# A change to a kernel

A Trainium2 kernel in raw Bass. Each change is traced through the code before it is run; then its result is given, and at the end why.

## The inputs

From the reference program:

~~~python
kernel_name = 'mk_conv_seq_d4_conv_nhwc512_r4_6b8c22'
~~~

The reference program's inputs, by name, type and shape:

~~~text
x: float32 [8, 16, 16, 128]
L0_conv_gn_gamma: float32 [128]
L0_conv_gn_beta: float32 [128]
L0_conv_wq: float32 [128, 128]
L0_conv_bq: float32 [128]
L0_conv_wk: float32 [128, 128]
L0_conv_bk: float32 [128]
L0_conv_wv: float32 [128, 128]
L0_conv_bv: float32 [128]
L1_conv_Wq: float32 [128, 16]
L1_conv_bq: float32 [16]
L1_conv_Wk: float32 [128, 16]
L1_conv_bk: float32 [16]
L1_conv_Wv: float32 [128, 128]
L1_conv_bv: float32 [128]
L1_conv_gamma: float32 [1]
L2_conv_Wb: float32 [128, 16]
L2_conv_Wc: float32 [128, 16]
L2_conv_Wd: float32 [128, 128]
L2_conv_gamma: float32 [1]
L3_conv_w_q: float32 [128, 128]
L3_conv_b_q: float32 [128]
L3_conv_w_k: float32 [128, 128]
L3_conv_b_k: float32 [128]
L3_conv_w_v: float32 [128, 128]
L3_conv_b_v: float32 [128]
L3_conv_w_o: float32 [128, 128]
L3_conv_b_o: float32 [128]
~~~

## The kernel

This version passes the check below.

~~~python
import numpy as np
import concourse.bass as bass
from concourse import mybir
from contextlib import ExitStack
IMAGES, SIDE, C = 8, 16, 128
TOK = SIDE * SIDE
TILES = TOK // 128
GROUPS = 16
GN_EPS = 1e-3
DQK = C // 8
HEADS, DH = 8, 16
PSIDE = SIDE // 2
PTOK = PSIDE * PSIDE
HKEY = PTOK // HEADS
KEYS = HKEY * HEADS
STRIPS, STRIP = 4, 32
HALVES = HEADS // STRIPS
HTOK = TOK // HEADS
PAIRS = HEADS // 2
BANKS = 8
MASK_ROWS = STRIP // SIDE + 1
HALF = IMAGES // 2
BIG = float(2 ** 100)
def constants():
    n = np.full(PSIDE, 3.0)
    n[-1] = 2.0
    f = {"ident": np.eye(128), "group_avg": np.kron(np.eye(GROUPS), np.full((C // GROUPS,) * 2, 0.5 * GROUPS / C)),
         "inv_count": np.broadcast_to((1.0 / np.outer(n, n)).reshape(1, PTOK), (128, PTOK))}
    left, right = np.zeros((128, 128)), np.zeros((128, TILES * STRIP))
    rows = np.kron(np.eye(STRIP // SIDE), np.ones((1, SIDE)))
    left[:MASK_ROWS - 1], left[MASK_ROWS - 1] = np.tile(rows, STRIPS), 1.0
    right[:MASK_ROWS - 1], right[MASK_ROWS - 1] = np.tile(rows, TILES) * BIG, -BIG
    b = {"mask_left": left, "mask_right": right}
    return {k: v.astype(np.float32) for k, v in f.items()}, {k: v.astype(np.float32) for k, v in b.items()}
def arrange(i):
    def column(v):
        out = np.zeros((128, 1), np.float32)
        out[:v.shape[0], 0] = v
        return out
    def everywhere(v):
        return np.broadcast_to(v.reshape(1, -1), (128, v.size))
    def strips(w):
        out = np.zeros((w.shape[0], HEADS, STRIP), np.float32)
        out[:, :, 0:DH] = w.reshape(-1, HEADS, DH)
        return out.reshape(w.shape[0], HALVES * 128)
    def pair(k, v):
        both = np.stack([k.reshape(-1, HEADS, DH), v.reshape(-1, HEADS, DH)], axis=2)
        return np.repeat(both[:, :, None], STRIPS, axis=2)
    def strip(w):
        return np.concatenate([w, np.zeros((w.shape[0], STRIP - w.shape[1]), np.float32)], axis=1)
    bq3 = strips(i["L3_conv_b_q"].reshape(1, C)).reshape(HALVES, 128)
    bkv3 = pair(i["L3_conv_b_k"], i["L3_conv_b_v"]).reshape(HEADS, 128).T
    return [
        {"w0q": i["L0_conv_wq"], "w0k": i["L0_conv_wk"], "w0v": i["L0_conv_wv"],
         "gn_gamma": column(i["L0_conv_gn_gamma"]), "gn_beta": column(i["L0_conv_gn_beta"]),
         "bq0": column(i["L0_conv_bq"]), "bk0": column(i["L0_conv_bk"]), "bv0": column(i["L0_conv_bv"]),
         "bq1": column(i["L1_conv_bq"]), "bk1": column(i["L1_conv_bk"]), "bv1": column(i["L1_conv_bv"]),
         "gamma1": everywhere(i["L1_conv_gamma"]), "gamma2": everywhere(i["L2_conv_gamma"]), "bq3": bq3.T},
        {"w1q": strip(i["L1_conv_Wq"]), "w1k": strip(i["L1_conv_Wk"]), "w1v": i["L1_conv_Wv"],
         "w2q": strip(i["L2_conv_Wb"]), "w2k": strip(i["L2_conv_Wc"]), "w2v": i["L2_conv_Wd"]},
        {"w3q": strips(i["L3_conv_w_q"]), "w3o": i["L3_conv_w_o"], "bo3": column(i["L3_conv_b_o"]), "bkv3": bkv3,
         "w3kv": pair(i["L3_conv_w_k"], i["L3_conv_w_v"]).reshape(128, HEADS * 128)},
    ]
def build(nc, x, packs, out):
    f32, bf16 = mybir.dt.float32, mybir.dt.bfloat16
    ALU, ACT, AX = mybir.AluOpType, mybir.ActivationFunctionType, mybir.AxisListType
    x_v = x.rearrange("b (t a) w c -> (a w) b t c", t=TILES)
    out_v = out.rearrange("b (t a) w c -> b (a w) t c", t=TILES)
    ctx = ExitStack()
    with ctx:
        def sb(name, shape, dt=f32):
            return ctx.enter_context(nc.sbuf_tensor(name, shape, dt))
        def sem(name):
            return ctx.enter_context(nc.semaphore(name))
        CONST_F, CONST_B, W0, W12, W3 = range(5)
        packed = [sb(f"packed{n}", [128, ap.shape[1]], bf16 if n == CONST_B else f32) for n, (ap, _) in enumerate(packs)]
        part = {name: packed[n][:, a:b] for n, (_, where) in enumerate(packs) for name, (a, b) in where.items()}
        ident, group_avg, inv_count = part["ident"], part["group_avg"], part["inv_count"]
        mask_l, mask_r = part["mask_left"][0:MASK_ROWS, :], part["mask_right"][0:MASK_ROWS, :]
        x_all = sb("x_all", [128, IMAGES, TILES, C])
        x_in = [x_all[:, g] for g in range(IMAGES)]
        xT = [sb(f"xT{g}", [128, TOK]) for g in range(IMAGES)]
        qT = [sb(f"qT{g}", [128, 2, TOK]) for g in range(IMAGES)]
        v = [sb(f"v{g}", [128, TILES, C]) for g in range(IMAGES)]
        prob = [sb(f"prob{g}", [128, TILES, 512]) for g in range(IMAGES)]
        probT = [sb(f"probT{g}", [128, TILES, 512]) for g in range(IMAGES)]
        negmax = [sb(f"negmax{g}", [128, TILES, HEADS]) for g in range(IMAGES)]
        total = [sb(f"total{g}", [128, TILES]) for g in range(IMAGES)]
        inv = [sb(f"inv{g}", [128, TILES, HEADS]) for g in range(IMAGES)]
        stats = sb("stats", [128, IMAGES, 2, 3])
        means = sb("means", [128, IMAGES])
        spread = sb("spread", [128, IMAGES, 2])
        scale_gn, shift_gn = sb("scale_gn", [128, IMAGES]), sb("shift_gn", [128, IMAGES])
        var_gn, neg_half = sb("var_gn", [128, IMAGES]), sb("neg_half", [128, HALF])
        warm, warm_up = sb("warm", [128, 1]), sb("warm_up", [128, TOK], bf16)
        poolT = [sb(f"poolT{i}", [128, 2, PSIDE, PSIDE]) for i in range(IMAGES // 2)]
        kdiag = [sb(f"kdiag{i}", [128, STRIPS, 2 * HEADS * KEYS]) for i in range(IMAGES // 2)]
        vdiag = [sb(f"vdiag{i}", [128, 2 * HEADS, 2, DH]) for i in range(IMAGES // 2)]
        windows = [probT[g][:, 1, 0:TOK].rearrange("p (t q) -> p t q", t=TILES) for g in range(IMAGES)]
        poolW = [prob[g][:, 0, 0:SIDE * PSIDE].rearrange("p (h w) -> p h w", w=PSIDE) for g in range(IMAGES)]
        oT, y, xb = [qT[g][:, 0, :] for g in range(IMAGES)], x_in, [qT[g][:, 1, :] for g in range(IMAGES)]
        bank = [ctx.enter_context(nc.psum_tensor(f"bank{b}", [128, 512], f32)) for b in range(BANKS)]
        steps = [("norm", 0, 0), ("qk", 0, 4), ("v", 0, 3), ("scores", 0, 3), ("scale", 0, 2), ("probT", 0, 3), ("o", 0, 6)]
        steps += [("qk", 1, 1), ("v", 1, 1), ("scores", 1, 2), ("turn", 1, 2), ("o", 1, 2)]
        steps += [("qk", 2, 1), ("v", 2, 1), ("scores", 2, 3), ("scale", 2, 2), ("probT", 2, 2), ("o", 2, 2)]
        steps += [("pool", 3, 1), ("kv", 3, 3), ("q", 3, 3), ("vd", 3, 1), ("scores3", 3, 1), ("share3", 3, 2), ("probT3", 3, 2),
                  ("xb", 3, 1), ("pv", 3, 1), ("x", 3, 2), ("y", 3, 6)]
        due, start = [], 0
        for n, (kind, layer, distance) in enumerate(steps):
            start += distance
            for g in range(IMAGES):
                if kind not in ("kv", "vd") and (kind, layer) not in (("qk", 1), ("qk", 2)):
                    due.append((start + g, -n, kind, layer, g))
                elif g % 2:
                    due.append((start + g, -n, kind, layer, g - 1))
        sequence = [task[2:] for task in sorted(due)]
        sequence.insert(sequence.index(("qk", 1, 0)), ("setup", 1, 0))
        sequence.insert(sequence.index(("qk", 0, 1)), ("group var", 0, HALF))
        order = [("xT", 0, 0), ("xT", 0, 2)]
        order += [("xT", 0, 4), ("group mean", 0, 0), ("xT", 0, 6), ("group var", 0, 0)]
        order += [("group mean", 0, HALF)]
        parts_of = {"kv": ("kv0", "kv1"), "scores3": ("scores0", "scores1"), "probT3": ("probT0", "probT1"),
                    "norm": (), "scale": (), "turn": (), "pool": (), "setup": (), "xb": (), "share3": ()}
        for step, layer, g in sequence:
            order += [(kind, layer, g) for kind in parts_of.get(step, (step,))]
        place = {tile: n for n, tile in enumerate(order)}
        filled = [sem(f"filled{b}") for b in range(BANKS)]
        drained = [sem(f"drained{b}") for b in range(BANKS)]
        def psum(kind, layer, g=0):
            return bank[place[kind, layer, g] % BANKS]
        def filled_by(kind, layer, g=0):
            return filled[place[kind, layer, g] % BANKS], 1
        def drained_by(kind, layer, g=0):
            return drained[place[kind, layer, g] % BANKS], 1
        def count(kind, layer, g=0):
            return place[kind, layer, g] // BANKS + 1
        def wait_filled(eng, kind, layer, g=0):
            eng.wait_ge(filled[place[kind, layer, g] % BANKS], count(kind, layer, g))
        def wait_drained(eng, kind, layer, g=0):
            eng.wait_ge(drained[place[kind, layer, g] % BANKS], count(kind, layer, g))
        def view(ap, n):
            return ap.rearrange("p (n f) -> p n f", n=n)
        s_packed = [sem(f"packed_loaded{n}") for n in range(len(packs))]
        s_x = [sem(f"x_loaded{g}") for g in range(IMAGES)]
        s_y = sem("y_stored")
        s_warm, s_half, s_zero = sem("warm_up_set"), sem("half_set"), sem("zeros_set")
        s_gated, s_bias = sem("gates_applied"), sem("biases_scaled")
        s_norm, s_moments, s_rstd, s_factors, s_normed = (sem(n) for n in (
            "norm_step", "channel_moments", "inverse_deviations", "norm_factors", "x_normed"))
        s_windows, s_turn = sem("windows_cleared"), sem("window_step")
        s_max, s_inv, s_scaled0, s_scaled1 = (sem(n) for n in ("max_ready", "inv_ready", "prob0_scaled", "prob1_scaled"))
        s_strips_act = sem("kdiag_strips_by_scalar")
        s_pool, s_xb = sem("pool_step"), sem("output_bias_added")
        s_strips, s_max3, s_exp3, s_inv3, s_share3 = (sem(n) for n in (
            "kdiag_strips_by_vector", "max3_ready", "exp3_ready", "inv3_step", "prob3_scaled"))
        def nth(step, layer, g):
            return [(s, l, n) for s, l, n in sequence if s == step].index((step, layer, g)) + 1
        def keys_of(layer):
            return STRIP if layer == 1 else TOK
        def kv_strip(g, k, b):
            at, half = slice(STRIP * b, STRIP * b + STRIP), HEADS // 2
            to = kdiag[g // 2][at, b, :].rearrange("p (j c m) -> p c j m", c=HEADS, m=HKEY)[:, half * k:half * k + half, :, :]
            return to, prob[g + k][at, 1, :].rearrange("p (c j m) -> p c j m", c=half, m=HKEY)
        POOL_STEPS, TURN_STEPS = 5, 3
        DVE_STRIPS = 1
        EARLY, LATE = 2, 2
        block = ctx.enter_context(nc.Block())
        def clear_kdiag(eng, g):
            at = slice(g % 2 * HEADS * KEYS, (g % 2 + 1) * HEADS * KEYS)
            eng.memset(kdiag[g // 2][:, :, at], 0.0).then_inc(s_zero, 1)
        @block.sync
        def _(sp):
            for g in range(0, IMAGES, 4):
                sp.dma_start(x_all[:, g:g + 2], x_v[:, g:g + 2]).then_inc(s_x[g], 16)
            sp.dma_start(packed[W0][:, :], packs[W0][0]).then_inc(s_packed[W0], 16)
            for g in range(IMAGES):
                wait_drained(sp, "y", 3, g)
                sp.dma_start(out_v[g], y[g][:, :, :]).then_inc(s_y, 16)
            sp.wait_ge(s_y, 16 * IMAGES)
        @block.gpsimd
        def _(pool):
            nc.gpsimd.memset(neg_half[:, :], -0.5).then_inc(s_half, 1)
            pool.wait_ge(s_half, 1)
            for g in range(EARLY, IMAGES - LATE):
                clear_kdiag(nc.gpsimd, g)
            for n in range(2):
                wait_drained(pool, "group var", 0, n * HALF)
                at = slice(n * HALF, (n + 1) * HALF)
                nc.gpsimd.tensor_tensor(var_gn[:, at], var_gn[:, at], neg_half[:, :], ALU.pow).then_inc(s_rstd, 1)
            pool.wait_ge(s_packed[W12], 16)
            pool.wait_ge(s_packed[W0], 16)
            for w, gate in (("w1v", "gamma1"), ("w2v", "gamma2")):
                nc.gpsimd.tensor_scalar(part[w], part[w], part[gate], None, ALU.mult).then_inc(s_gated, 1)
            for g in range(IMAGES):
                nc.gpsimd.memset(windows[g], 0.0).then_inc(s_windows, 1)
            for late in range(IMAGES - LATE, IMAGES):
                clear_kdiag(nc.gpsimd, late)
            for i in range(IMAGES // 2):
                nc.gpsimd.memset(vdiag[i][:, :, :, :], 0.0).then_inc(s_zero, 1)
            for step, layer, g in sequence:
                if step == "scale":
                    pool.wait_ge(s_inv, nth("scale", layer, g))
                    p = prob[g][:, 1, 0:keys_of(layer)]
                    nc.gpsimd.tensor_tensor(p, p, inv[g][:, 1, 0:1].broadcast_to([128, keys_of(layer)]), ALU.mult)\
                        .then_inc(s_scaled1, 1)
                if step == "share3":
                    pool.wait_ge(s_inv3, 2 * (g + 1))
                    for t in range(TILES):
                        p = view(prob[g][:, t, :], HEADS)
                        nc.gpsimd.tensor_tensor(p, p, inv[g][:, t, :].unsqueeze(2).broadcast_to([128, HEADS, KEYS]), ALU.mult)\
                            .then_inc(s_share3, 1)
                if step == "xb":
                    wait_filled(pool, "scores1", 3, g)
                    nc.gpsimd.tensor_scalar(xb[g], xT[g][:, :], part["bo3"], None, ALU.add).then_inc(s_xb, 1)
                if step == "pool":
                    wait_drained(pool, "o", 2, g)
                    xi = xT[g][:, :].rearrange("p (h w) -> p h w", w=SIDE)
                    w, p = poolW[g], poolT[g // 2][:, g % 2, :, :]
                    first = g * POOL_STEPS
                    nc.gpsimd.tensor_tensor(w[:, :, :], xi[:, :, 0::2], xi[:, :, 1::2], ALU.add).then_inc(s_pool, 1)
                    pool.wait_ge(s_pool, first + 1)
                    nc.gpsimd.tensor_tensor(w[:, :, 0:PSIDE - 1], w[:, :, 0:PSIDE - 1], xi[:, :, 2::2], ALU.add)\
                        .then_inc(s_pool, 1)
                    pool.wait_ge(s_pool, first + 2)
                    nc.gpsimd.tensor_tensor(p, w[:, 0::2, :], w[:, 1::2, :], ALU.add).then_inc(s_pool, 1)
                    pool.wait_ge(s_pool, first + 3)
                    nc.gpsimd.tensor_tensor(p[:, 0:PSIDE - 1, :], p[:, 0:PSIDE - 1, :], w[:, 2::2, :], ALU.add).then_inc(s_pool, 1)
                    pool.wait_ge(s_pool, first + 4)
                    nc.gpsimd.tensor_tensor(p, p, view(inv_count, PSIDE), ALU.mult).then_inc(s_pool, 1)
        @block.scalar
        def _(act):
            act.dma_start(packed[CONST_F][:, :], packs[CONST_F][0]).then_inc(s_packed[CONST_F], 16)
            for g in range(2, IMAGES, 4):
                act.dma_start(x_all[:, g:g + 2], x_v[:, g:g + 2]).then_inc(s_x[g], 16)
            act.dma_start(packed[W12][:, :], packs[W12][0]).then_inc(s_packed[W12], 16)
            act.dma_start(packed[CONST_B][:, :], packs[CONST_B][0]).then_inc(s_packed[CONST_B], 16)
            act.dma_start(packed[W3][:, :], packs[W3][0]).then_inc(s_packed[W3], 16)
            def normalise(g):
                act.wait_ge(s_factors, 2 * (g // HALF + 1))
                raw = view(psum("xT", 0, g - g % 2)[:, :], 2)[:, g % 2, :] if g < HALF else xT[g][:, :]
                nc.scalar.activation(xT[g][:, :], raw, ACT.Identity, bias=shift_gn[:, g:g + 1], scale=scale_gn[:, g:g + 1])\
                    .then_inc(*(drained_by("xT", 0, g - 1) if g < HALF and g % 2 else (s_normed, 1)))
            def values(layer, g):
                wait_filled(act, "v", layer, g)
                nc.scalar.activation(v[g][:, :, :], view(psum("v", layer, g)[:, 0:TOK], TILES), ACT.Copy)\
                    .then_inc(*drained_by("v", layer, g))
            def queries_keys(layer, g):
                wait_filled(act, "qk", layer, g)
                for n in range(2 * 2):
                    to, ps = qT[g + n // 2][0:DQK, n % 2, :], psum("qk", layer, g)[STRIP * n:STRIP * n + DQK, 0:TOK]
                    if layer == 1:
                        last = nc.scalar.activation(to, ps, ACT.Relu, bias=part[("bq1", "bk1")[n % 2]][0:DQK])
                    else:
                        last = nc.scalar.activation(to, ps, ACT.Copy)
                last.then_inc(*drained_by("qk", layer, g))
            def exponentials(layer, g):
                keys = keys_of(layer)
                act.wait_ge(s_max, nth("scores", layer, g))
                for t in range(TILES):
                    last = nc.scalar.activation(prob[g][:, t, 0:keys], psum("scores", layer, g)[:, keys * t:keys * t + keys],
                                                ACT.Exp, bias=negmax[g][:, t, 0:1], accum_out=total[g][:, t:t + 1])
                last.then_inc(*drained_by("scores", layer, g))
            def kv_strips(g):
                for k in range(2):
                    wait_drained(act, f"kv{k}", 3, g)
                    for b in range(DVE_STRIPS, STRIPS):
                        last = nc.scalar.activation(*kv_strip(g, k, b), ACT.Copy)
                last.then_inc(s_strips_act, 1)
            def queries3(g):
                wait_filled(act, "q", 3, g)
                for a in range(HALVES):
                    last = nc.scalar.activation(qT[g][:, a, :], psum("q", 3, g)[:, TOK * a:TOK * a + TOK], ACT.Identity,
                                                bias=part["bq3"][:, a:a + 1], scale=float(DH) ** -0.5)
                last.then_inc(*drained_by("q", 3, g))
            def values3(g):
                wait_filled(act, "vd", 3, g)
                ps = psum("vd", 3, g)[:, 0:2 * PAIRS * STRIP].rearrange("p (i e) -> p i e", e=STRIP)
                vd = vdiag[g // 2][:, :, :, :].rearrange("p (i two) c e -> p i two c e", two=2)
                for c2 in range(2):
                    for odd in range(2):
                        last = nc.scalar.activation(vd[KEYS * c2:KEYS * c2 + KEYS, :, odd, c2, :],
                                                    ps[KEYS * odd:KEYS * odd + KEYS, :, DH:], ACT.Copy)
                last.then_inc(*drained_by("vd", 3, g))
            act.wait_ge(s_packed[CONST_F], 16)
            nc.scalar.activation(warm[:, :], ident[:, 0:1], ACT.Exp)
            for g in range(HALF, IMAGES, 2):
                wait_filled(act, "xT", 0, g)
                for n in range(2):
                    last = nc.scalar.activation(xT[g + n][:, :], view(psum("xT", 0, g)[:, :], 2)[:, n, :], ACT.Copy)
                last.then_inc(*drained_by("xT", 0, g))
            for step, layer, g in sequence:
                if step == "norm":
                    normalise(g)
                if step == "qk" and layer > 0:
                    queries_keys(layer, g)
                if step == "v":
                    values(layer, g)
                if step == "scores":
                    exponentials(layer, g)
                if step == "probT":
                    wait_filled(act, "probT", layer, g)
                    keys = TILES * keys_of(layer)
                    nc.scalar.activation(probT[g][:, 0, 0:keys], psum("probT", layer, g)[:, 0:keys], ACT.Copy)\
                        .then_inc(*drained_by("probT", layer, g))
                if step == "kv":
                    if g == 0:
                        act.wait_ge(s_zero, IMAGES + IMAGES // 2)
                    kv_strips(g)
                if step == "q":
                    if g == 0:
                        act.wait_ge(s_bias, 2)
                    queries3(g)
                if step == "vd":
                    values3(g)
                if step == "scores3":
                    for t in range(TILES):
                        wait_drained(act, f"scores{t}", 3, g)
                        nc.scalar.activation(prob[g][:, t, :], prob[g][:, t, :], ACT.Exp).then_inc(s_exp3, 1)
                if step == "probT3":
                    for t in range(TILES):
                        wait_filled(act, f"probT{t}", 3, g)
                        nc.scalar.activation(probT[g][:, t, :], psum(f"probT{t}", 3, g)[:, :], ACT.Copy)\
                            .then_inc(*drained_by(f"probT{t}", 3, g))
                if step == "x":
                    wait_filled(act, "x", 3, g)
                    nc.scalar.activation(y[g], view(psum("x", 3, g)[:, 0:TOK], TILES), ACT.Copy).then_inc(*drained_by("x", 3, g))
                if step == "pv":
                    wait_filled(act, "pv", 3, g)
                    nc.scalar.activation(oT[g], psum("pv", 3, g)[:, 0:TOK], ACT.Copy).then_inc(*drained_by("pv", 3, g))
        @block.vector
        def _(dve):
            steps = [0]
            def link(ins):
                ins.then_inc(s_norm, 1)
                steps[0] += 1
                dve.wait_ge(s_norm, steps[0])
            def moments(g):
                (wait_filled if g < HALF else wait_drained)(dve, "xT", 0, g - g % 2)
                raw = view(psum("xT", 0, g - g % 2)[:, :], 2)[:, g % 2, :] if g < HALF else xT[g][:, :]
                nc.vector.bn_stats(stats[:, g, :, :], raw).then_inc(s_moments, 1)
            def deviations(g):
                at = slice(g, g + HALF)
                dve.wait_ge(s_moments, g + HALF)
                link(nc.vector.tensor_scalar(stats[:, at, :, 2], stats[:, at, :, 2], 2.0 / TOK, GN_EPS, ALU.mult, ALU.add))
                wait_filled(dve, "group mean", 0, g)
                link(nc.vector.tensor_reduce(out=means[:, at], in_=psum("group mean", 0, g)[:, 0:2 * HALF].rearrange(
                    "p (g h) -> p g h", h=2), op=ALU.add, axis=AX.X))
                link(nc.vector.tensor_tensor(spread[:, at, :], stats[:, at, :, 1],
                                             means[:, at].unsqueeze(2).broadcast_to([128, HALF, 2]), ALU.subtract))
                link(nc.vector.tensor_tensor(spread[:, at, :], spread[:, at, :], spread[:, at, :], ALU.mult))
                nc.vector.tensor_tensor(spread[:, at, :], spread[:, at, :], stats[:, at, :, 2], ALU.add)\
                    .then_inc(*drained_by("group mean", 0, g))
            def variances(g):
                at = slice(g, g + HALF)
                wait_filled(dve, "group var", 0, g)
                nc.vector.tensor_reduce(out=var_gn[:, at], in_=psum("group var", 0, g)[:, 0:2 * HALF].rearrange("p (g h) -> p g h", h=2),
                                        op=ALU.add, axis=AX.X).then_inc(*drained_by("group var", 0, g))
                dve.wait_ge(s_packed[W0], 16)
                link(nc.vector.tensor_scalar(means[:, at], means[:, at], -1.0, part["gn_gamma"], ALU.mult, ALU.mult))
            def factors(g):
                at = slice(g, g + HALF)
                dve.wait_ge(s_rstd, g // HALF + 1)
                nc.vector.tensor_scalar(scale_gn[:, at], var_gn[:, at], part["gn_gamma"], None, ALU.mult).then_inc(s_factors, 1)
                link(nc.vector.tensor_tensor(shift_gn[:, at], means[:, at], var_gn[:, at], ALU.mult))
                nc.vector.tensor_scalar(shift_gn[:, at], shift_gn[:, at], part["gn_beta"], None, ALU.add).then_inc(s_factors, 1)
            def prepare():
                nc.vector.tensor_scalar(part["bv1"], part["bv1"], part["gamma1"], None, ALU.mult).then_inc(s_bias, 1)
                nc.vector.tensor_scalar(part["bq3"], part["bq3"], float(DH) ** -0.5, None, ALU.mult).then_inc(s_bias, 1)
                dve.wait_ge(s_bias, 2)
            def queries_keys0(g):
                wait_filled(dve, "qk", 0, g)
                ps = psum("qk", 0, g)
                nc.vector.tensor_scalar(qT[g][:, 0, :], ps[:, 0:TOK], part["bq0"], float(C) ** -0.5, ALU.add, ALU.mult)
                nc.vector.tensor_scalar(qT[g][:, 1, :], ps[:, TOK:], part["bk0"], None, ALU.add).then_inc(*drained_by("qk", 0, g))
            def maxima(layer, g):
                wait_filled(dve, "scores", layer, g)
                nc.vector.tensor_reduce(out=negmax[g][:, :, 0], in_=view(psum("scores", layer, g)[:, 0:TILES * keys_of(layer)], TILES),
                                        op=ALU.max, axis=AX.X, negate=True).then_inc(s_max, 1)
            def scale_prob(layer, g):
                wait_drained(dve, "scores", layer, g)
                nc.vector.reciprocal(inv[g][:, :, 0], total[g][:, :]).then_inc(s_inv, 1)
                dve.wait_ge(s_inv, nth("scale", layer, g))
                p = prob[g][:, 0, 0:keys_of(layer)]
                nc.vector.tensor_scalar(p, p, inv[g][:, 0, 0:1], None, ALU.mult).then_inc(s_scaled0, 1)
            def turn_windows(g):
                wait_drained(dve, "scores", 1, g)
                nc.vector.reciprocal(inv[g][:, :, 0], total[g][:, :]).then_inc(s_turn, 1)
                dve.wait_ge(s_turn, TURN_STEPS * g + 1)
                p = prob[g][:, :, 0:STRIP]
                nc.vector.tensor_tensor(p, p, inv[g][:, :, 0:1].broadcast_to([128, TILES, STRIP]), ALU.mult).then_inc(s_turn, 1)
                dve.wait_ge(s_turn, TURN_STEPS * g + 2)
                dve.wait_ge(s_windows, g + 1)
                for s in range(STRIPS):
                    at = slice(STRIP * s, STRIP * s + STRIP)
                    last = nc.vector.transpose(windows[g][at, :, at], p[at])
                last.then_inc(s_turn, 1)
            def update(layer, g):
                wait_filled(dve, "o", layer, g)
                ps = psum("o", layer, g)[:, 0:TOK]
                if layer < 2:
                    last = nc.vector.scalar_tensor_tensor(out=xT[g][:, :], in0=ps, scalar=part[("bv0", "bv1")[layer]],
                                                          in1=xT[g][:, :], op0=ALU.add, op1=ALU.add)
                else:
                    last = nc.vector.tensor_tensor(xT[g][:, :], ps, xT[g][:, :], ALU.add)
                last.then_inc(*drained_by("o", layer, g))
            def scores3(g, t):
                wait_filled(dve, f"scores{t}", 3, g)
                s3 = view(psum(f"scores{t}", 3, g)[:, :], HEADS)
                nc.vector.tensor_reduce(out=negmax[g][:, t, :], in_=s3, op=ALU.max, axis=AX.X, negate=True).then_inc(s_max3, 1)
                dve.wait_ge(s_max3, TILES * g + t + 1)
                nc.vector.tensor_tensor(view(prob[g][:, t, :], HEADS), s3,
                                        negmax[g][:, t, :].unsqueeze(2).broadcast_to([128, HEADS, KEYS]), ALU.add)\
                    .then_inc(*drained_by(f"scores{t}", 3, g))
            def sums3(g):
                dve.wait_ge(s_exp3, TILES * (g + 1))
                nc.vector.tensor_reduce(out=inv[g][:, :, :], in_=prob[g][:, :, :].rearrange("p t (c m) -> p t c m", c=HEADS),
                                        op=ALU.add, axis=AX.X).then_inc(s_inv3, 1)
                dve.wait_ge(s_inv3, 2 * g + 1)
                nc.vector.reciprocal(inv[g][:, :, :], inv[g][:, :, :]).then_inc(s_inv3, 1)
            nc.vector.memset(warm_up[:, :], 0.0).then_inc(s_warm, 1)
            for g in range(EARLY):
                clear_kdiag(nc.vector, g)
            for g in range(HALF):
                moments(g)
            deviations(0)
            moments(HALF)
            variances(0)
            moments(HALF + 1)
            moments(HALF + 2)
            factors(0)
            moments(HALF + 3)
            deviations(HALF)
            variances(HALF)
            factors(HALF)
            for step, layer, g in sequence:
                if step == "qk" and layer == 0:
                    queries_keys0(g)
                if step == "setup":
                    prepare()
                if step == "scores":
                    maxima(layer, g)
                if step == "scale":
                    scale_prob(layer, g)
                if step == "turn":
                    turn_windows(g)
                if step == "o":
                    update(layer, g)
                if step == "kv":
                    if g == 0:
                        dve.wait_ge(s_packed[W3], 16)
                        dve.wait_ge(s_zero, IMAGES + IMAGES // 2)
                    half = HEADS // 2
                    for k in range(2):
                        wait_filled(dve, f"kv{k}", 3, g)
                        bias = part["bkv3"][:, half * k:half * k + half].unsqueeze(2).broadcast_to([128, half, 2 * PTOK])
                        nc.vector.tensor_tensor(view(prob[g + k][:, 1, :], half), view(psum(f"kv{k}", 3, g)[:, :], half), bias,
                                                ALU.add).then_inc(*drained_by(f"kv{k}", 3, g))
                    for k in range(2):
                        wait_drained(dve, f"kv{k}", 3, g)
                        for b in range(DVE_STRIPS):
                            last = nc.vector.tensor_copy(*kv_strip(g, k, b))
                    last.then_inc(s_strips, 1)
                if step == "scores3":
                    for t in range(TILES):
                        scores3(g, t)
                if step == "share3":
                    sums3(g)
                if step == "y":
                    wait_filled(dve, "y", 3, g)
                    wait_drained(dve, "x", 3, g)
                    nc.vector.tensor_tensor(y[g], view(psum("y", 3, g)[:, 0:TOK], TILES), y[g], ALU.add)\
                        .then_inc(*drained_by("y", 3, g))
        @block.tensor
        def _(pe):
            mm, transpose = nc.tensor.matmul, nc.tensor.transpose
            def begin(kind, layer, g=0):
                b, n = place[kind, layer, g] % BANKS, count(kind, layer, g)
                if n > 1:
                    pe.wait_ge(drained[b], n - 1)
                return bank[b]
            def averages(kind, g, of):
                mm(begin(kind, 0, g)[:, 0:2 * HALF], group_avg, of, start=True, stop=True).then_inc(*filled_by(kind, 0, g))
            def image_ready(layer, g):
                if layer == 0 and g < HALF and g % 2:
                    wait_drained(pe, "xT", 0, g - 1)
                elif layer == 0:
                    pe.wait_ge(s_normed, g // 2 + 1 if g < HALF else g - HALF // 2 + 1)
                else:
                    wait_drained(pe, "o", layer - 1, g)
            def project(layer, g):
                image_ready(layer, g)
                ps = begin("qk", layer, g)
                if layer == 0:
                    mm(ps[:, 0:TOK], part["w0q"], xT[g][:, :], start=True, stop=True)
                    last = mm(ps[:, TOK:], part["w0k"], xT[g][:, :], start=True, stop=True)
                else:
                    image_ready(layer, g + 1)
                    for n in range(2 * 2):
                        last = mm(ps[STRIP * n:STRIP * n + STRIP, 0:TOK], part[f"w{layer}" + "qk"[n % 2]], xT[g + n // 2][:, :],
                                  start=True, stop=True)
                last.then_inc(*filled_by("qk", layer, g))
            def values(layer, g):
                image_ready(layer, g)
                ps = begin("v", layer, g)
                for t in range(TILES):
                    last = mm(ps[:, C * t:C * t + C], xT[g][:, 128 * t:128 * t + 128], part[f"w{layer}v"], start=True, stop=True)
                last.then_inc(*filled_by("v", layer, g))
            def score(layer, g):
                wait_drained(pe, "qk", layer, g if layer == 0 else g - g % 2)
                q, k = (qT[g][0:C if layer == 0 else DQK, n, :] for n in range(2))
                ps = begin("scores", layer, g)
                if layer == 1:
                    mm(ps[:, 0:TILES * STRIP], mask_l, mask_r, start=True, stop=False, skip_group_check=True)
                for t in range(TILES):
                    at = slice(128 * t, 128 * t + 128)
                    if layer == 1:
                        for s in range(STRIPS):
                            rows = slice(128 * t + STRIP * s, 128 * t + STRIP * s + STRIP)
                            last = mm(ps[STRIP * s:STRIP * s + STRIP, STRIP * t:STRIP * t + STRIP], q[:, rows], k[:, rows],
                                      start=False, stop=t == TILES - 1, skip_group_check=True)
                    else:
                        last = mm(ps[:, TOK * t:TOK * t + TOK], q[:, at], k, start=True, stop=True)
                last.then_inc(*filled_by("scores", layer, g))
            def turn_prob(layer, g):
                ps = begin("probT", layer, g)
                for t, scaled in enumerate((s_scaled0, s_scaled1)):
                    pe.wait_ge(scaled, nth("scale", layer, g))
                    for k in range(keys_of(layer) // 128):
                        last = transpose(ps[:, TOK * k + 128 * t:TOK * k + 128 * t + 128], prob[g][:, t, 128 * k:128 * k + 128], ident)
                last.then_inc(*filled_by("probT", layer, g))
            def apply(layer, g):
                wait_drained(pe, "v", layer, g)
                if layer == 1:
                    pe.wait_ge(s_turn, TURN_STEPS * (g + 1))
                else:
                    wait_drained(pe, "probT", layer, g)
                vals = v[g]
                ps = begin("o", layer, g)
                for k in range(TILES):
                    if layer == 1:
                        last = mm(ps[:, 128 * k:128 * k + 128], vals[:, k, :], windows[g][:, k, :],
                                  start=True, stop=True)
                    else:
                        last = mm(ps[:, 0:TOK], vals[:, k, :], probT[g][:, 0, TOK * k:TOK * k + TOK], start=k == 0, stop=k == TILES - 1)
                last.then_inc(*filled_by("o", layer, g))
            def keys_values3(g):
                pe.wait_ge(s_pool, (g + 2) * POOL_STEPS)
                half = HEADS // 2
                for k in range(2):
                    ps = begin(f"kv{k}", 3, g)
                    for c in range(half * k, half * k + half):
                        at = 128 * (c % half)
                        last = mm(ps[:, at:at + 2 * PTOK], part["w3kv"][:, 128 * c:128 * c + 128],
                                  poolT[g // 2][:, :, :, :].rearrange("p i h w -> p (i h w)"), start=True, stop=True)
                    last.then_inc(*filled_by(f"kv{k}", 3, g))
            def queries3(g):
                ps = begin("q", 3, g)
                for a in range(HALVES):
                    last = mm(ps[:, TOK * a:TOK * a + TOK], part["w3q"][:, 128 * a:128 * a + 128], xT[g][:, :], start=True, stop=True)
                last.then_inc(*filled_by("q", 3, g))
            def turn_values3(g):
                pe.wait_ge(s_strips, g // 2 + 1)
                ps = begin("vd", 3, g)
                for i in range(2 * PAIRS):
                    last = transpose(ps[:, STRIP * i:STRIP * i + STRIP], kdiag[g // 2][0:STRIP, 0, 128 * i:128 * i + 128],
                                     ident[0:STRIP, 0:STRIP])
                last.then_inc(*filled_by("vd", 3, g))
            def score3(g, t):
                wait_drained(pe, "q", 3, g)
                pe.wait_ge(s_strips, g // 2 + 1)
                pe.wait_ge(s_strips_act, g // 2 + 1)
                ps = begin(f"scores{t}", 3, g)
                for a in range(HALVES):
                    for s in range(STRIPS):
                        j = STRIPS * t + s
                        key = KEYS * (HEADS * (g % 2) + j)
                        last = mm(view(ps[STRIP * s:STRIP * s + STRIP, TOK * a:TOK * a + TOK], STRIPS),
                                  qT[g][:, a, HTOK * j:HTOK * j + HTOK], kdiag[g // 2][:, :, key:key + KEYS], start=True, stop=True)
                last.then_inc(*filled_by(f"scores{t}", 3, g))
            def turn_prob3(g, t):
                pe.wait_ge(s_share3, TILES * g + t + 1)
                ps = begin(f"probT{t}", 3, g)
                for p in range(PAIRS):
                    last = transpose(ps[:, 128 * p:128 * p + 128], prob[g][:, t, 128 * p:128 * p + 128], ident)
                last.then_inc(*filled_by(f"probT{t}", 3, g))
            def apply3(g):
                wait_drained(pe, "vd", 3, g - g % 2)
                ps = begin("pv", 3, g)
                for t in range(TILES):
                    wait_drained(pe, f"probT{t}", 3, g)
                    for p in range(PAIRS):
                        for s in range(STRIPS):
                            at, j = HTOK * (STRIPS * t + s), STRIPS * t + s
                            last = mm(ps[STRIP * p:STRIP * p + STRIP, at:at + HTOK],
                                      vdiag[g // 2][:, HEADS * (g % 2) + j, :, :].rearrange("p c e -> p (c e)"),
                                      probT[g][:, t, 128 * p + STRIP * s:128 * p + STRIP * s + STRIP], start=True, stop=True)
                last.then_inc(*filled_by("pv", 3, g))
            def turn_back(g):
                pe.wait_ge(s_xb, g + 1)
                ps = begin("x", 3, g)
                for t in range(TILES):
                    last = transpose(ps[:, C * t:C * t + C], xb[g][:, 128 * t:128 * t + 128], ident)
                last.then_inc(*filled_by("x", 3, g))
            def out3(g):
                wait_drained(pe, "pv", 3, g)
                ps = begin("y", 3, g)
                for t in range(TILES):
                    last = mm(ps[:, C * t:C * t + C], oT[g][:, 128 * t:128 * t + 128], part["w3o"], start=True, stop=True)
                last.then_inc(*filled_by("y", 3, g))
            def turn_images(g):
                pe.wait_ge(s_x[g], 16)
                ps = begin("xT", 0, g)
                for n in range(2 * TILES):
                    last = transpose(ps[:, 128 * n:128 * n + 128], x_in[g + n // TILES][:, n % TILES, :], ident)
                last.then_inc(*filled_by("xT", 0, g))
            def group_means(g):
                pe.wait_ge(s_moments, g + HALF)
                averages("group mean", g, stats[:, g:g + HALF, :, 1])
            def group_variances(g):
                wait_drained(pe, "group mean", 0, g)
                averages("group var", g, spread[:, g:g + HALF, :])
            def keep_warm(times):
                for _ in range(times):
                    mm(bank[BANKS - 1][:, 0:TOK], warm_up[:, 0:128], warm_up[:, :], start=True, stop=True)
            FIRST = 13
            AFTER = (2, 2, 2, 8, 4)
            pe.wait_ge(s_warm, 1)
            keep_warm(FIRST)
            pe.wait_ge(s_packed[CONST_F], 16)
            turn_images(0)
            keep_warm(AFTER[0])
            turn_images(2)
            turn_images(4)
            keep_warm(AFTER[1])
            group_means(0)
            turn_images(6)
            keep_warm(AFTER[2])
            group_variances(0)
            keep_warm(AFTER[3])
            group_means(HALF)
            keep_warm(AFTER[4])
            pe.wait_ge(s_packed[W0], 16)
            for step, layer, g in sequence:
                if step == "qk":
                    if layer == 1 and g == 0:
                        pe.wait_ge(s_packed[W12], 16)
                        pe.wait_ge(s_gated, 2)
                    project(layer, g)
                if step == "group var":
                    group_variances(g)
                if step == "v":
                    values(layer, g)
                if step == "scores":
                    if layer == 1 and g == 0:
                        pe.wait_ge(s_packed[CONST_B], 16)
                    score(layer, g)
                if step == "probT":
                    turn_prob(layer, g)
                if step == "o":
                    apply(layer, g)
                if step in ("q", "kv") and g == 0:
                    pe.wait_ge(s_packed[W3], 16)
                if step == "kv":
                    keys_values3(g)
                if step == "q":
                    queries3(g)
                if step == "vd":
                    turn_values3(g)
                if step == "scores3":
                    for t in range(TILES):
                        score3(g, t)
                if step == "probT3":
                    for t in range(TILES):
                        turn_prob3(g, t)
                if step == "pv":
                    apply3(g)
                if step == "x":
                    turn_back(g)
                if step == "y":
                    out3(g)
def kernel(**inputs):
    import numpy as _np
    import ml_dtypes as _mld
    import concourse.bacc as _bacc
    from concourse import mybir as _mybir
    from concourse.bass_utils import run_bass_kernel_spmd as _run
    nc = _bacc.Bacc("TRN2", target_bir_lowering=False, num_devices=1)
    inputs = {k: _np.asarray(v) for k, v in inputs.items()}
    arrays = {"in_x_dram": _np.ascontiguousarray(inputs["x"])}
    groups = [*constants(), *arrange(inputs)]
    packs = []
    for n, group in enumerate(groups):
        where, at = {}, 0
        for name, a in group.items():
            where[name] = (at, at + a.shape[1])
            at += a.shape[1]
        a = _np.ascontiguousarray(_np.concatenate(list(group.values()), axis=1))
        if n == 1:
            a = a.astype(_mld.bfloat16)
        arrays[f"in_pack{n}_dram"] = a
        packs.append((nc.dram_tensor(f"in_pack{n}_dram", a.shape, _mybir.dt.from_np(a.dtype), kind="ExternalInput").ap(), where))
    x = nc.dram_tensor("in_x_dram", inputs["x"].shape, _mybir.dt.float32, kind="ExternalInput").ap()
    out = nc.dram_tensor("out_0_dram", (IMAGES, SIDE, SIDE, C), _mybir.dt.float32, kind="ExternalOutput").ap()
    build(nc, x, packs, out)
    r = _run(nc, [arrays], core_ids=[0])
    return r.results[0]["out_0_dram"]
~~~

## The check

Each version is built for the chip and then run in the instruction-level simulator with its race detector on. The run must end, and the outputs must be finite and agree with the reference within bounds. A version can fail by a data race, a semaphore race, a deadlock, NaN or inf, wrong values, a read of memory that it has not written, or a refusal by the build. The simulator fills memory that was never written with NaN and refuses most reads of bytes that still belong to an earlier tile. The race detector takes semaphore waits and drains, with what follows from them, as order. Queue order serves between TensorE's matmuls and transposes, except in the row-tile case below; on another engine it does not order a compute instruction's write after an earlier compute instruction's read, whatever the distance. It also counts as data races, when nothing orders them, two engines on one PSUM bank and 32-partition quadrant, reads included; two matmuls from different row tiles of one tiling mode into one bank and quadrant; and two Pool instructions in which different Q7 cores both read or both write the same 16 partitions, the cores being counted from each operand's start partition. A wait on an engine's compute instruction covers its earlier compute instructions. Most reads of SBUF or PSUM bytes last written under another tensor's name are refused, padding included.

## Change 1, to the kernel above

~~~diff
--- before.py
+++ after.py
@@ -148,7 +148,7 @@
         s_norm, s_moments, s_rstd, s_factors, s_normed = (sem(n) for n in (
             "norm_step", "channel_moments", "inverse_deviations", "norm_factors", "x_normed"))
         s_windows, s_turn = sem("windows_cleared"), sem("window_step")
-        s_max, s_inv, s_scaled0, s_scaled1 = (sem(n) for n in ("max_ready", "inv_ready", "prob0_scaled", "prob1_scaled"))
+        s_max, s_inv, s_scaled = (sem(n) for n in ("max_ready", "inv_ready", "prob_scaled"))
         s_strips_act = sem("kdiag_strips_by_scalar")
         s_pool, s_xb = sem("pool_step"), sem("output_bias_added")
         s_strips, s_max3, s_exp3, s_inv3, s_share3 = (sem(n) for n in (
@@ -198,11 +198,6 @@
             for i in range(IMAGES // 2):
                 nc.gpsimd.memset(vdiag[i][:, :, :, :], 0.0).then_inc(s_zero, 1)
             for step, layer, g in sequence:
-                if step == "scale":
-                    pool.wait_ge(s_inv, nth("scale", layer, g))
-                    p = prob[g][:, 1, 0:keys_of(layer)]
-                    nc.gpsimd.tensor_tensor(p, p, inv[g][:, 1, 0:1].broadcast_to([128, keys_of(layer)]), ALU.mult)\
-                        .then_inc(s_scaled1, 1)
                 if step == "share3":
                     pool.wait_ge(s_inv3, 2 * (g + 1))
                     for t in range(TILES):
@@ -380,8 +375,8 @@
                 wait_drained(dve, "scores", layer, g)
                 nc.vector.reciprocal(inv[g][:, :, 0], total[g][:, :]).then_inc(s_inv, 1)
                 dve.wait_ge(s_inv, nth("scale", layer, g))
-                p = prob[g][:, 0, 0:keys_of(layer)]
-                nc.vector.tensor_scalar(p, p, inv[g][:, 0, 0:1], None, ALU.mult).then_inc(s_scaled0, 1)
+                p = prob[g][:, :, 0:TOK]
+                nc.vector.tensor_tensor(p, p, inv[g][:, :, 0:1].broadcast_to([128, TILES, TOK]), ALU.mult).then_inc(s_scaled, 1)
             def turn_windows(g):
                 wait_drained(dve, "scores", 1, g)
                 nc.vector.reciprocal(inv[g][:, :, 0], total[g][:, :]).then_inc(s_turn, 1)
@@ -523,8 +518,8 @@
                 last.then_inc(*filled_by("scores", layer, g))
             def turn_prob(layer, g):
                 ps = begin("probT", layer, g)
-                for t, scaled in enumerate((s_scaled0, s_scaled1)):
-                    pe.wait_ge(scaled, nth("scale", layer, g))
+                pe.wait_ge(s_scaled, nth("scale", layer, g))
+                for t in range(TILES):
                     for k in range(keys_of(layer) // 128):
                         last = transpose(ps[:, TOK * k + 128 * t:TOK * k + 128 * t + 128], prob[g][:, t, 128 * k:128 * k + 128], ident)
                 last.then_inc(*filled_by("probT", layer, g))
@@ -642,13 +637,13 @@
             pe.wait_ge(s_packed[W0], 16)
             for step, layer, g in sequence:
                 if step == "qk":
-                    if layer == 1 and g == 0:
-                        pe.wait_ge(s_packed[W12], 16)
-                        pe.wait_ge(s_gated, 2)
                     project(layer, g)
                 if step == "group var":
                     group_variances(g)
                 if step == "v":
+                    if layer == 1 and g == 0:
+                        pe.wait_ge(s_packed[W12], 16)
+                        pe.wait_ge(s_gated, 2)
                     values(layer, g)
                 if step == "scores":
                     if layer == 1 and g == 0:
~~~

### Trace

1. The hunks, in order.
- Semaphores: `s_scaled0` and `s_scaled1` become one `s_scaled`.
- Pool: the "scale" block goes, with its `pool.wait_ge(s_inv, ...)` and its write of `prob[g][:, 1, ...]`.
- VectorE `scale_prob`: one `tensor_tensor` over `prob[g][:, :, 0:TOK]` with a broadcast of `inv[g][:, :, 0:1]`, incrementing `s_scaled`.
- TensorE `turn_prob`: one wait on `s_scaled` before both tiles' transposes.
- TensorE loop: the waits on `s_packed[W12]` and `s_gated` move from ("qk", 1, 0) to ("v", 1, 0).

2. Counts on `s_scaled`. "scale" steps exist for layers 0 and 2, eight each, and VectorE alone increments, once per `scale_prob`. `nth("scale", 0, 0)` = 1, (0, 7) = 8, (2, 0) = 9, (2, 7) = 16. Starts by running sum: norm 0, qk0 4, v0 7, scores0 10, scale0 12, probT0 15, o0 21, qk1 22, v1 23, scores1 25, turn 27, o1 29, qk2 30, v2 31, scores2 34, scale2 36. Scale0 runs at 12 to 19 and scale2 at 36 to 43, so the increments follow `nth`. One incrementer, and each waited value is met by exactly one instruction. PSUM `order` does not change, since "scale" maps to `()`.

3. The new `tensor_tensor`. `keys_of(0)` = `keys_of(2)` = 256 = `TOK`, so `p` is [128, 2, 256] and covers what the two old instructions covered. `exponentials` writes `prob[g][:, t, 0:keys]` and `total[g]`, its last activation carries `drained_by("scores")`, and `scale_prob` opens with `wait_drained(dve, "scores", layer, g)`. `reciprocal(inv[g][:, :, 0], total[g][:, :])` writes both tiles' factors, and `dve.wait_ge(s_inv, nth(...))` stands between it and the new read. Both inputs are fp32 in SBUF and start at partition 0, so the quadrant hang condition for two SBUF inputs is not met. The transposes read `prob[g]` behind `pe.wait_ge(s_scaled, ...)`.

4. Later writers after the new read. Layer 0: `exponentials(1, g)` rewrites `prob[g]` behind `s_max`, which follows filled "scores" 1, a matmul issued after the probT0 transposes that waited on `s_scaled`. `turn_windows` rewrites `inv[g]` behind `wait_drained(dve, "scores", 1, g)`, the same chain. Layer 2: `poolW[g]` in `prob[g][:, 0]` is written behind `wait_drained(pool, "o", 2, g)`, which follows `apply`, probT drained and `s_scaled`. The kv bias write to `prob[g + k][:, 1, :]` waits on filled kv. All are ordered.

5. What went with the Pool block: the `s_inv` waits only. Pool's remaining steps carry their own waits (`s_inv3`, filled "scores1", drained "o" 2). Before, the memsets of `windows`, late `kdiag` and `vdiag` already came ahead of the first scale step, so their timing against earlier waits is unchanged. One thing is lost: `pe.wait_ge(s_scaled1, 1)` was a wait on a Pool instruction issued after `pool.wait_ge(s_packed[W12], 16)` and after the gating. It gave TensorE an implied order on the W12 load from probT (0, 0) on.

6. A second implied order lost: `windows[g]` is `probT[g][:, 1, 0:TOK]`. ScalarE's layer 0 copy writes `probT[g][:, 0, 0:512]`, other bytes. VectorE waits `s_windows`. ScalarE's layer 3 write of `probT[g][:, 1, :]` follows `s_share3` from Pool. This closes.

7. The moved waits. Is `project(1, 0)` issued before ("v", 1, 0)? The qk1 entries for odd g are due at 22 + 1 = 23 with image 0; v1 for image 0 is due at 23 + 0 = 23. The tie is broken by `-n`: qk1 has n = 7, v1 has n = 8, and −8 sorts before −7. So ("v", 1, 0) comes first. At time 23 the order is ("v", 1, 0), ("qk", 1, 0), ("o", 0, 2), with "setup" inserted just before the qk. No step reading `w1q`, `w1k` or `w1v` comes earlier: v1 at 23 is the first layer 1 matmul.

8. So TensorE executes `pe.wait_ge(s_packed[W12], 16)` and `pe.wait_ge(s_gated, 2)` before `values(1, 0)` reads `w1v`, and `project(1, 0)` follows in the same stream, reading `w1q` and `w1k` after the wait. In the old version `values(1, 0)` stood ahead of the waits and was covered by `s_scaled1`; the move puts back explicitly what step 5 removed. `s_gated` has two increments, both from Pool, and the wait is for the full 2. Layer 2's `w2q`, `w2k`, `w2v` are read from time 31 on.

9. Other users of the lost chain. Who reads W0 or W12 data without a wait of its own? ScalarE's `queries_keys(1, g)` reads `bq1`, `bk1` from W0 behind filled "qk", and TensorE waited `s_packed[W0]`. VectorE's `prepare()` writes `bv1` and `bq3` and reads `gamma1`, behind `dve.wait_ge(s_packed[W0], 16)` in `variances`. Pool's gating reads `gamma1` and `gamma2` and writes `w1v`, `w2v`; `prepare` only reads `gamma1`, and `bv1` and `bq3` are different columns. No conflict in bytes.

10. `s_zero`: waits are for 8 + 4 = 12, the full total (2 VectorE, 4 + 2 + 4 Pool). Unchanged by the diff.

11. Pool's own neighbours. With the scale steps gone, the `vdiag` memsets are followed directly by the first "pool" step, behind `wait_drained(pool, "o", 2, 0)`. The check's rule on Q7 cores concerns different cores on the same 16 partitions; every Pool operand here starts at partition 0 and spans 128, so each core keeps its own partitions. `poolW[g]` writes `prob[g]`, formerly last touched on Pool by the scale multiply, now by nothing on Pool. The `pow` on `var_gn` is consumed behind `s_rstd`.

12. Deadlock. TensorE at probT (0, g), time 15 + g, waits for scale (0, g), time 12 + g, on VectorE, which needs only drained "scores" (0, g) from time 10 + g. `turn_prob` calls `begin` first, as a wait on a bank eight places back. `s_gated` needs Pool past drained "group var" (0, 4), which TensorE fills before ("qk", 0, 1), long before time 23. No cycle forms.

13. Values. Both tiles are multiplied by their own reciprocal, `inv[g][:, t, 0]` broadcast over 256 keys, the same arithmetic in fp32.

14. Weighing. No fault was found. The riskiest new access is `project(1, 0)` reading `w1q` and `w1k` with its own waits removed and the `s_scaled1` chain gone. It is closed by `pe.wait_ge(s_packed[W12], 16)` under ("v", 1, 0), which the `-n` tie-break places first at time 23. The version is expected to pass.

Verdict before the run: it passes the check (chance of passing: 90 in 100).

### Result

The version passed the check. It also gave the right result on a Trainium2 chip.

## Why change 1 passed

A near version failed with a data race:

~~~text
RaceCondition: Single-core race (core 0)
READ(packed3) without proper synchronization with prior op WRITE(packed3) that updates packed_loaded3 to 16, but this READ only waited on packed_loaded3 >= 0. The prior op is SDMA packets on HWDGE queue of Activation (qActDynamicHW) engines 0,1,2,3,4,5,6,7,8,9,10,11,12,13,14,15 (#3 on engine 0).
Prior Instruction I-227 : ACT DMACopy out=[dt.float32@packed3_set:[[384, 128], [1, 384]]] in=[dt.float32@in_pack3_dram_set:[[384, 128], [1, 384]]] queue=qActDynamicHW mode=Copy oob_is_err=True cce_op=AluOpType.bypass single_packet=False ant_dge_precooked=True  update:S[packed_loaded3]+=16
[cut]
~~~

From that version to this one:

~~~diff
--- before.py
+++ after.py
@@ -638,11 +638,11 @@
             for step, layer, g in sequence:
                 if step == "qk":
-                    if layer == 1 and g == 0:
-                        pe.wait_ge(s_packed[W12], 16)
-                        pe.wait_ge(s_gated, 2)
                     project(layer, g)
                 if step == "group var":
                     group_variances(g)
                 if step == "v":
+                    if layer == 1 and g == 0:
+                        pe.wait_ge(s_packed[W12], 16)
+                        pe.wait_ge(s_gated, 2)
                     values(layer, g)
                 if step == "scores":
~~~

The most exposed place was TensorE's first read of `packed[W12]`. Between a load and a TensorE read the check takes semaphore waits and drains, with what follows from them, as order, and the Trainium skill, "DMA: Bandwidth & Descriptors", states that only the full increment of 16 means the data has landed.

In the passing kernel the waits on `s_packed[W12]` and `s_gated` stood under ("qk", 1, 0), yet ("v", 1, 0) is issued first: both are due at 23, and `-n` sorts −8 before −7. What protected `values(1, 0)` there was the wait on `s_scaled1` in `turn_prob`, from time 15. Pool raised it after `pool.wait_ge(s_packed[W12], 16)` and after gating `w1v`. Deleting Pool's "scale" block removes that chain.

The near version left the waits under "qk". Its message names `packed3`, which is W12 (384 columns: 32 + 32 + 128, twice), written by I-227, and a read that waited only for `packed_loaded3 >= 0`. The reader is cut from the message, but the code leaves only the `values(1, 0)` matmuls on `w1v`: Pool's gating and every later TensorE read of W12 stand behind a wait for 16.

This version puts `pe.wait_ge(s_packed[W12], 16)` and `pe.wait_ge(s_gated, 2)` ahead of `values(layer, g)`. They cover the load and the gating, and `project(1, 0)` follows on the same engine. No run shows the near version on a chip: not run.

The trace in hindsight. Steps 7 and 8 decided it: the tie at time 23 puts ("v", 1, 0) ahead of ("qk", 1, 0), so the moved waits precede every read of W12 by TensorE. Step 5 had already found the lost `s_scaled1` chain that makes the move necessary.



Step 14 named `project(1, 0)` as the riskiest access. The near version's race on `packed3` points to `values(1, 0)` reading `w1v`, which step 8 covered; the same wait closes both. The pass settles step 11's question on Pool's neighbouring instructions and step 12's on deadlock. No step rested on left-out lines or a guess.

To carry over. When work moves off an engine and its semaphore is deleted, list what the waiting engine learned through that semaphore, such as an earlier DMA wait or an in-place scaling of weights. Then sort the generated schedule by hand, ties included, to see that an explicit wait precedes the first reader.
